# A change to a kernel

A Trainium2 kernel in raw Bass. Each change is traced through the code before it is run; then its result is given, and at the end why.

## The inputs

From the reference program:

~~~python
kernel_name = 'mk_gnn_preln_d4_gnn_r8_d1b5dc'
~~~

The reference program's inputs, by name, type and shape:

~~~text
x: float32 [384, 1024]
src: int32 [6144]
dst: int32 [6144]
edge_type_5: int32 [6144]
edge_type_8: int32 [6144]
edge_weight: float32 [6144]
L0_gnn_edge_type_weights: float32 [4]
L0_gnn_wq: float32 [1024, 1024]
L0_gnn_bq: float32 [1024]
L0_gnn_wk: float32 [1024, 1024]
L0_gnn_bk: float32 [1024]
L0_gnn_wv: float32 [1024, 1024]
L0_gnn_bv: float32 [1024]
L0_gnn_wiq: float32 [1024, 1024]
L0_gnn_biq: float32 [1024]
L0_gnn_wik: float32 [1024, 1024]
L0_gnn_bik: float32 [1024]
L0_gnn_wiv: float32 [1024, 1024]
L0_gnn_biv: float32 [1024]
L0_gnn_wo: float32 [1024, 1024]
L0_gnn_bo: float32 [1024]
L1_gnn_weight: float32 [8, 1024, 1024]
L1_gnn_root: float32 [1024, 1024]
L1_gnn_bias: float32 [1024]
L1_gnn_w_gate: float32 [2048, 1024]
L1_gnn_b_gate: float32 [1024]
L2_gnn_W_self0: float32 [1024, 1024]
L2_gnn_W_neigh0: float32 [1024, 1024]
L2_gnn_b0: float32 [1024]
L2_gnn_W_self1: float32 [1024, 1024]
L2_gnn_W_neigh1: float32 [1024, 1024]
L2_gnn_b1: float32 [1024]
L3_gnn_bias: float32 [1024]
~~~

## The kernel

This version passes the check below. Parts that the changes do not touch are left out, as marked.

~~~python
from contextlib import ExitStack
import concourse.bass as bass
from concourse import mybir
ALU = mybir.AluOpType
ACT = mybir.ActivationFunctionType
AX = mybir.AxisListType
F32 = mybir.dt.float32
F32R = mybir.dt.float32r
I32 = mybir.dt.int32
P = 128
RING = 4
EPS = 1e-5
MASKED = -1e30
def need(eng, sem, value):
    if not (isinstance(value, int) and value <= 0):
        eng.wait_ge(sem, value)
class Chain:
    def __init__(self, eng, sem):
        self.eng, self.sem, self.n = eng, sem, 0
    def __call__(self, instruction):
        self.n = self.n + 1
        instruction.then_inc(self.sem, 1)
        self.eng.wait_ge(self.sem, self.n)
def build(nc, x, src, dst, et5, et8, ew, etw, wq, bq, wk, bk, wv, bv, wiq, biq, wik, bik, wiv, biv,
          wo, bo, rel_w, root, bias1, w_gate, b_gate, w_self0, w_neigh0, b0, w_self1, w_neigh1, b1,
          bias3, out):
    N, D = x.shape
    E = src.shape[0]
    R = rel_w.shape[0]
    H = 16
    DH = D // H
    NT = N // P
    KT = D // P
    EC = E // P
    HALF = D // 2
# ... lines 36 to 42 stand in the diff
    with ctx:
        def sb(name, shape, dt, scope=ctx):
            return scope.enter_context(nc.sbuf_tensor(name, shape, dt))
        def sem(name):
            return ctx.enter_context(nc.semaphore(name))
        xres = sb("xres", [P, NT, D], F32)
# ... lines 49 to 65 stand in the diff
        edge_val = sb("edge_val", [P, EC], F32)
        type_val = sb("type_val", [P, EC], F32)
        weight_sum = sb("weight_sum", [P, EC], F32)
        cell = sb("cell", [P, 3, EC], I32)
        brow = sb("brow", [P, D], F32)
        bcol = sb("bcol", [P, 7 * KT], F32)
        b_in = sb("b_in", [7 * KT, P], F32)
        stats = sb("stats", [P, NT, 2, 6], F32)
        mv = sb("mv", [P, NT, 2], F32)
        std = sb("std", [P, NT, 1], F32)
        rstd = sb("rstd", [P, NT, 1], F32)
        shift = sb("shift", [P, NT, 1], F32)
        epsc = sb("epsc", [P, 1], F32)
        raw = [sb(f"raw{i}", [P, D], F32) for i in range(RING)]
        whi = [sb(f"whi{i}", [P, KT, P], F32R) for i in range(RING)]
        wlo = [sb(f"wlo{i}", [P, KT, P], F32R) for i in range(RING)]
        wt = [xres[:, i, :] for i in range(2)]
        wt_tiles = [w.rearrange("p (c f o) -> p f c o", c=4, f=KT) for w in wt]
        whi_row = [w[:, :, :].rearrange("p k n -> p (k n)") for w in whi]
# ... lines 85 to 104 left out
        sc = xres[:, :, :].rearrange("p t d -> p (t d)")[:, 0:2 * NT * N].rearrange(
            "p (b t n) -> p b t n", b=2, t=NT)
        y_t = brow[:, 0:2 * N].rearrange("p (b n) -> p b n", b=2)
        with ExitStack() as scope:
# ... lines 109 to 115 left out
            u = sb("u", [P, NT, D], F32, scope)
            w3 = [sb(f"w3_{s}", [P, NT, N], F32R, scope) for s in ("hi", "lo")]
# ... lines 118 to 131 stand in the diff
            start_turned start_hi start_lo bcol_made
            half_stats_made var_ready std_ready shift_ready h_ready
            turned turn_hi turn_lo
            tile_turned weight_turned w_hi w_lo w_used out_hi out_lo
# ... lines 136 to 141 left out
            mid_ready x_based x_done w3_hi w3_lo out_based out_psum out_done
            vec_chain pool_chain sum_ready inv_made held_vec held_pool""".split()
        S = {n: sem(n) for n in names}
# ... lines 145 to 150 stand in the diff
        T_WO = 6 * KT
        T_ROOT = 7 * KT
# ... lines 153 to 165 left out
        START = ((0, 0, KT), (1, 0, KT), (2, 0, KT // 2), (2, KT // 2, KT))
        def start_block(nt, k0, k1):
            return ps[:, 2 + 2 * nt + k0 // 4:2 + 2 * nt + k1 // 4, :].rearrange("p b (k n) -> p (b k) n", n=P)
        H_FIRST = (3, 7, 13, 21, 25)
        H_ALL = (4, 10, 16, 22, 25)
        KEY, REL_KEY, KEY_T, TYPE = range(4)
        def use_of_slot(g, j):
# ... lines 173 to 178 stand in the diff
            return not isinstance(i, int) or i * 4 + o < H
        def is_head(i, o, n):
            return isinstance(i, int) and i * 4 + o == n
        block = ctx.enter_context(nc.Block())
# ... lines 183 to 193 stand in the diff
                              rows_d[s // R, s % R * CHUNKS * P:(s % R + 1) * CHUNKS * P].partition_broadcast(P))\
                   .then_inc(rows_in[s % RING], 16)
            def weight_rows(r):
                for f, row in enumerate((rows_d[0], ew)):
                    s = 2 * R + 2 * r + f
                    sp_.wait_ge(S["rows_free"], s - RING + 1)
                    sp_.dma_start(rows_b[:, s % RING, :], row[r * CHUNKS * P:(r + 1) * CHUNKS * P]
                                  .partition_broadcast(P)).then_inc(rows_in[s % RING], 16)
            def relation_counts(r):
# ... lines 203 to 205 left out
                sp_.dma_start(rel_r[:, r % 2, :, :].bitcast(F32), plane(count_d, r)).then_inc(rel_in[r % 2], 16)
            def load(t0, rows_of, n):
                def four(i4):
                    for s in range(RING):
                        t = t0 + i4 + s
                        if t0 >= T_ROOT + RING:
                            sp_.wait_ge(S["w_lo"], t - RING + 1)
# ... lines 213 to 224 left out
            def load_in_pieces(g, of_tile, before):
                for j in range(KT):
                    before(g * KT + j)
                    need(sp_, S["tile_turned"], g * KT + j - RING + 1)
# ... lines 229 to 232 left out
            def tables(t):
                if t == 1:
                    sp_.wait_ge(S["edge_rows"], 1)
                    sp_.dma_start(rows_d.rearrange("f (c p) -> c f p", p=P), e_row[:, KEY:REL_KEY + 1, :])\
                       .then_inc(S["rows_stored"], 16)
                if t == 2:
# ... lines 239 to 249 stand in the diff
                if t % 3 == 0 and 2 <= t // 3 < R + 2:
                    sp_.dma_start(plane(count_d, t // 3 - 2), zeros).then_inc(S["tables_zeroed"], 16)
                if t == 3 * (R + 2):
                    sp_.dma_start(plane(weight_d, 0), zeros).then_inc(S["weights_zeroed"], 16)
            for g, w in enumerate((wq, wk, wv)):
                load_in_pieces(g, w.rearrange("(c j o) (b f) -> j b o c f", c=4, j=KT, b=PIECES), tables)
            def stage_q(i, o):
                r0 = DH * (o % 2)
                need(sp_, S["scores_ready"], (i * 4 + (o - 1)) * NT)
# ... lines 259 to 261 left out
            for g, w in enumerate((wiq, wik, wiv)):
                if g == 2:
                    sp_.wait_ge(S["q_cleared"], 4)
                    sp_.wait_ge(S["out_lo"], O_CREDIT + 4 * KT)
                    stage_q(0, 0)
# ... lines 267 to 273 stand in the diff
                sp_.dma_start(v_st[:, o % 2, :, :, :].bitcast(F32),
                              v_rows[:, :, :, bass.ds((i * 2 + o) * P, P)].bitcast(F32))\
# ... lines 276 to 283 left out
            for o in range(2, 4):
                stage_q(3, o)
# ... lines 286 to 292 stand in the diff
            weight_rows(1)
            load(T_ROOT + RING, lambda i: root[bass.ds((i + RING) * P, P), :], 1)
            def load_relation(r):
                for k in range(KT):
# ... lines 297 to 300 left out
                    sp_.wait_ge(S["w_lo"], t - RING + 1)
                    sp_.dma_start(raw[k % RING][:, :], rel_w[r, P * k:P * k + P, :]).then_inc(raw_in[k % RING], 16)
            for r in range(R):
# ... lines 304 to 311 stand in the diff
                sp_.wait_ge(S["out_based"], nt + 1)
                sp_.dma_start(out.rearrange("(t p) d -> p t d", p=P)[:, nt, N:D],
# ... lines 314 to 320 left out
        def _(pe):
            pe.wait_ge(S["ident_made"], 2)
            pe.wait_ge(S["edge_rows"], 1)
# ... lines 324 to 331 stand in the diff
                    mm = pe.transpose(ps[:, 6 + y % 2, P * nt:P * nt + P],
                                      source[:, nt, P * f:P * f + P], ident[:, :])
                mm.then_inc(S["turned"], 1)
            def turn_weight(g, j):
                pe.wait_ge(raw_in[j % RING], use_of_slot(g, j))
                if j >= 2:
                    pe.wait_ge(S["w_lo"], g * KT + (j - 1))
                for k in range(KT):
                    mm = pe.transpose(ps[:, 4 - 2 * (j % 2) + k // 4, P * (k % 4):P * (k % 4) + P],
                                      raw[j % RING][:, P * k:P * k + P], ident[:, :])
                mm.then_inc(S["weight_turned"], 1)
            def column_tile(g, j, a):
                pe.wait_ge(S["w_lo"], g * KT + (j + 1))
                i = 0
                for k in range(KT):
                    for stationary, moving in ((whi, 0), (whi, 1), (wlo, 0)):
                        mm = pe.matmul(ps[:, j % 2, 0:N], stationary[j % RING][:, k, :],
# ... lines 349 to 351 left out
            for n, (nt, k0, k1) in enumerate(START):
                pe.wait_ge(S["h_ready"], n + 1)
                for k in range(k0, k1):
# ... lines 355 to 362 stand in the diff
                    if last and j >= KT - 2:
# ... lines 364 to 371 left out
            def turn_v(m):
                for s in range(2):
                    need(pe, (S["v_hi"], S["v_lo"])[s], m)
                    for f in range(KT):
                        mm = pe.transpose(ps[:, 4 + 2 * s + f // 4, P * (f % 4):P * (f % 4) + P],
                                          acts[:, 2, s, f, P * m:P * m + P].bitcast(F32), ident[:, :])
# ... lines 378 to 414 left out
            pe.wait_ge(S["w_lo"], T_WO + 2)
# ... lines 416 to 428 left out
            pe.wait_ge(S["head_lo"], O_CREDIT + H)
            pe.wait_ge(S["scores_read"], H * NT)
# ... lines 431 to 453 left out
            def row_block(t, slot, stationary, k, first=False, bank_free=None):
                pe.wait_ge(S["w_lo"], t + 1)
# ... lines 456 to 460 left out
            def last_two_blocks(t, one, two, two_ready):
                pe.wait_ge(S["w_lo"], t + 2)
# ... lines 463 to 564 left out
            for nt in range(NT):
                i = 0
                for k in range(NT):
                    for a, w in ((0, 0), (0, 1), (1, 0)):
                        mm = pe.matmul(ps[:, nt, 0:N], h_t[a][:, k, P * nt:P * nt + P], w3[w][:, k, :],
                                       start=i == 0, stop=i == 3 * NT - 1)
                        i += 1
# ... lines 572 to 587 stand in the diff
            def norm_relu(n, nt, target, parts):
                act.wait_ge(S["shift_ready"], NT * n + nt + 1)
                for part in parts:
                    act.activation(target[:, nt, part], xres[:, nt, part], ACT.Relu, bias=shift[:, nt, :],
                                   scale=rstd[:, nt, :]).then_inc(S["h_ready"], 1)
            def turned_high(y, target):
                act.wait_ge(S["turned"], y + 1)
                act.activation(target, ps[:, 6 + y % 2, 0:N], ACT.Copy).then_inc(S["turn_hi"], 1)
            def layer_norm(n, target, parts, y0=None):
                norm_std(n, 0)
                norm_relu(n, 0, target, parts[:1])
                norm_std(n, 1)
                norm_std(n, 2)
# ... lines 601 to 608 left out
            def norm_relu_0(nt, k0, k1):
                act.wait_ge(S["shift_ready"], nt + 1)
                act.activation(h0[:, nt, :].rearrange("p (f b i) -> p b f i", f=KT, b=4)[:, :, k0:k1],
                               xres[:, nt, :].rearrange("p (b f i) -> p b f i", f=KT, b=4)[:, :, k0:k1],
                               ACT.Relu, bias=shift[:, nt, :], scale=rstd[:, nt, :]).then_inc(S["h_ready"], 1)
            def start_high(n):
                nt, k0, k1 = START[n]
                act.wait_ge(S["start_turned"], n + 1)
# ... lines 617 to 636 stand in the diff
                act.activation(whi[j % RING][:, :, :].rearrange("p f (c o) -> p f c o", c=4), wt_tiles[j % 2],
                               ACT.Copy).then_inc(S["w_hi"], 1)
            def column_high(g, j):
# ... lines 640 to 642 left out
                act.activation(whi[j % RING][:, :, :],
                               ps[:, b:b + 2, :].rearrange("p b (k n) -> p (b k) n", n=P), ACT.Copy)\
                   .then_inc(S["w_hi"], 1)
            def row_high(t, slot, use):
                act.wait_ge(raw_in[slot], use)
                act.wait_ge(S["w_used"], t + 1)
# ... lines 649 to 659 stand in the diff
                        column_high(g + 1, j + 2 - KT)
                    else:
                        tile_high(g, j + 2)
                    act.wait_ge(S["w_used"], g * KT + (j + 1 + W_CREDIT))
                    act.activation(acts[:, a, 0, j, :], ps[:, j % 2, 0:N], ACT.Identity,
                                   bias=bcol[:, bass.ds(g * KT + j, 1)]).then_inc(S["out_hi"], 1)
# ... lines 666 to 670 left out
            def exps(i, o):
                for nt in range(NT):
                    act.wait_ge(S["scores_read"], (i * 4 + o) * NT + (nt + 1))
                    act.activation(sc[:, o % 2, nt, :], sc[:, o % 2, nt, :], ACT.Exp, scale=-1.0,
                                   bias=nmax[:, o % 2, nt:nt + 1],
                                   accum_out=rsum[:, o % 2, nt:nt + 1]).then_inc(S["exp_ready"], 1)
            def head(i, o):
                for m in range(NT):
                    act.wait_ge(S["probs_turned"], (i * 4 + o) * NT + (m + 1))
                    act.wait_ge(S["pv_done"], i * 4 + (o - 1 + PV_CREDIT))
                    act.activation(pt[0][:, o % 2, m, :], ps[:, NT + m, 0:N], ACT.Copy).then_inc(S["pt_hi"], 1)
# ... lines 682 to 702 left out
            act.wait_ge(S["probs_turned"], H * NT)
            act.dma_start(xres[:, :, :], x.rearrange("(t p) d -> p t d", p=P)).then_inc(S["x_in"], 16)
            head_out(3, 3)
            for j in range(KT):
# ... lines 707 to 712 left out
                act.activation(y_t[:, j % 2, :], ps[:, j % 2, 0:N], ACT.Identity,
                               bias=bcol[:, T_WO + j:T_WO + j + 1]).then_inc(S["y_evacuated"], 1)
            def bias_row(b, last_use, count):
                act.wait_ge(S[last_use], count)
                act.dma_start(brow[:, :], b.partition_broadcast(P)).then_inc(S["brow_in"], 16)
            def row_parts(n):
                for nt in range(NT):
# ... lines 720 to 724 left out
                    act.activation(h_row[0][:, nt, :], h[:, nt, :], ACT.Copy).then_inc(S["row_hi"], 1)
            def mean_high(q, k):
                act.wait_ge(S["agg_read"], q * (KT + 1) + (k + 2))
                act.activation(mean[0][:, k % 2, :], mean_f[:, k % 2, :], ACT.Copy).then_inc(S["mean_hi"], 1)
# ... lines 729 to 769 left out
            for nt in range(NT):
                for f in range(2):
                    half = slice(HALF * f, HALF * f + HALF)
# ... lines 773 to 775 left out
            turned_high(Y_MID, h_t[0][:, 0, :])
# ... lines 777 to 783 stand in the diff
            for f in range(NT):
                turned_high(Y_H3 + f, h_t[0][:, f, :])
        @block.vector
        def _(dve):
            link = Chain(dve, S["vec_chain"])
# ... lines 789 to 792 left out
            dve.sem_inc(S["mean_lo"], 1)
# ... lines 794 to 803 stand in the diff
                dve.wait_ge(S["half_stats_made"], 2 * NT * n + (NT + nt + 1 if n == 1 else 2 * nt + 2))
# ... lines 805 to 809 left out
            def norm_shift(n, nt):
                dve.wait_ge(S["std_ready"], NT * n + nt + 1)
                link(dve.reciprocal(rstd[:, nt, :], std[:, nt, :]))
                dve.scalar_tensor_tensor(shift[:, nt, :], mv[:, nt, 0:1], -1.0, rstd[:, nt, :], ALU.mult, ALU.mult)\
                   .then_inc(S["shift_ready"], 1)
            def layer_norm(n, complete):
                complete(0, lambda: None)
                complete(1, lambda: norm_shift(n, 0))
                complete(2, lambda: None)
                norm_shift(n, 1)
                norm_shift(n, 2)
            def start_stats(nt):
                dve.wait_ge(x_part[nt], 16)
                norm_stats(0, nt)
            start_stats(0)
            dve.wait_ge(S["edges_in"], 16 * 4)
            dve.scalar_tensor_tensor(e_row[:, KEY, :], e_in[:, 0, :], float(N), e_in[:, 1, :], ALU.mult, ALU.add)\
               .then_inc(S["key_made"], 1)
            dve.scalar_tensor_tensor(e_row[:, KEY_T, :], e_in[:, 1, :], float(N), e_in[:, 0, :], ALU.mult, ALU.add)
            dve.tensor_copy(e_row[:, TYPE, :], e_in[:, 3, :])
# ... lines 830 to 861 stand in the diff
                    dve.sem_inc(S["rows_free"], 1)
            def turned_low(y, target, hi):
                dve.wait_ge(S["turn_hi"], y + 1)
                dve.tensor_tensor(target, ps[:, 6 + y % 2, 0:N], hi.bitcast(F32), ALU.subtract).then_inc(S["turn_lo"], 1)
            def turn_tile(g, j):
                need(dve, S["w_lo"], g * KT + (j - 1))
                dve.wait_ge(raw_in[j % RING], use_in_pieces(g, j))
                dve.transpose(wt[j % 2], raw[j % RING][:, :]).then_inc(S["tile_turned"], 1)
            def tile_low(g, j):
                dve.wait_ge(S["w_hi"], g * KT + (j + 1))
                dve.tensor_tensor(wlo[j % RING][:, :, :].rearrange("p f (c o) -> p f c o", c=4), wt_tiles[j % 2],
                                  whi[j % RING][:, :, :].bitcast(F32).rearrange("p f (c o) -> p f c o", c=4),
                                  ALU.subtract).then_inc(S["w_lo"], 1)
            def column_low(g, j):
                dve.wait_ge(S["w_hi"], g * KT + (j + 1))
                b = 4 - 2 * (j % 2)
                dve.tensor_tensor(wlo[j % RING][:, :, :],
                                  ps[:, b:b + 2, :].rearrange("p b (k n) -> p (b k) n", n=P),
                                  whi[j % RING][:, :, :].bitcast(F32), ALU.subtract).then_inc(S["w_lo"], 1)
            def start_low(n):
                nt, k0, k1 = START[n]
                dve.wait_ge(S["start_hi"], n + 1)
                dve.tensor_tensor(acts[:, 0, 1, k0:k1, P * nt:P * nt + P], start_block(nt, k0, k1),
                                  acts[:, 0, 0, k0:k1, P * nt:P * nt + P].bitcast(F32), ALU.subtract)\
# ... lines 886 to 902 stand in the diff
                   .then_inc(S["w_lo"], 1)
            def eight_tiles(g, a, last=False):
                for j in range(KT):
# ... lines 906 to 909 left out
                    else:
                        tile_low(g, j + 2)
# ... lines 912 to 914 left out
                    dve.scalar_tensor_tensor(acts[:, a, 1, j, :], ps[:, j % 2, 0:N], bcol[:, bass.ds(g * KT + j, 1)],
                                             acts[:, a, 0, j, :].bitcast(F32), ALU.add, ALU.subtract)\
# ... lines 917 to 919 left out
            dve.wait_ge(S["mask_in"], 16)
            def score_max(i, o):
                for nt in range(NT):
# ... lines 923 to 925 left out
                    dve.tensor_tensor_reduce(sc[:, o % 2, nt, :], ps[:, nt, 0:N], mask[:, nt, :], -SCALE, 3e38,
                                             ALU.add, ALU.min, nmax[:, o % 2, nt:nt + 1]).then_inc(S["scores_read"], 1)
# ... lines 928 to 930 left out
            def normalise(i, o):
                invert_sum(i, o, NT - 1)
                dve.wait_ge(S["sum_inverted"], (i * 4 + (o + 1)) * NT)
                dve.tensor_scalar(sc[:, o % 2, NT - 1, :], sc[:, o % 2, NT - 1, :], rinv[:, o % 2, NT - 1:NT],
                                  None, ALU.mult).then_inc(S["probs_by_vec"], 1)
            def head(i, o):
                for m in range(NT):
# ... lines 938 to 943 left out
                    dve.tensor_tensor(pt[1][:, o % 2, m, :], ps[:, NT + m, 0:N], pt[0][:, o % 2, m, :].bitcast(F32),
                                      ALU.subtract).then_inc(S["pt_lo"], 1)
# ... lines 946 to 959 left out
            for m in range(NT):
                dve.wait_ge(S["v_turned"], 2 * m + 2)
                dve.tensor_copy(v_rows[:, 1, m, :], ps[:, 6:8, :].rearrange("p b n -> p (b n)")).then_inc(S["v_lo"], 1)
# ... lines 963 to 996 left out
            def read_counts(q):
                dve.wait_ge(S["agg_ready"], q * (KT + 1) + 1)
                dve.tensor_scalar(cnt[:, :], ps[:, 6, 0:N], 1.0, None, ALU.max).then_inc(S["agg_read"], 1)
# ... lines 1000 to 1009 left out
            def sum_weights(r, i, j):
                c = r * CHUNKS + j
                if j == 0:
                    for f in range(2):
# ... lines 1014 to 1021 stand in the diff
                    dve.sem_inc(S["rows_free"], 2)
            def relation(q, t0, last, i=None):
                for k in range(KT):
# ... lines 1025 to 1028 left out
                    if i is not None and k < CHUNKS:
# ... lines 1030 to 1096 left out
            add_bias(2, T_S1 - 1, h, "mid_ready")
            turned_low(Y_MID, h_t[1][:, 0, :], h_t[0][:, 0, :])
# ... lines 1099 to 1105 stand in the diff
            def summed(nt, meanwhile):
                sum_of(3, T_END - 1, nt)
                for f in range(2):
                    half = slice(HALF * f, HALF * f + HALF)
                    dve.tensor_tensor(xres[:, nt, half], xres[:, nt, half], ps[:, 2 * nt + f, :], ALU.add)\
# ... lines 1111 to 1119 left out
            for nt in range(NT):
                dve.wait_ge(S["out_psum"], nt + 1)
                dve.wait_ge(S["out_based"], nt + 1)
                dve.tensor_tensor(u[:, nt, 0:N], u[:, nt, 0:N], ps[:, nt, 0:N], ALU.add).then_inc(S["out_done"], 1)
        @block.gpsimd
        def _(pool):
            link = Chain(pool, S["pool_chain"])
            pool.memset(ident[:, :], 0.0).then_inc(S["ident_made"], 1)
            pool.wait_ge(S["ident_made"], 1)
            pool.affine_select(out=ident[:, :], in_=ident[:, :], compare_op=ALU.not_equal, fill=1.0, base=0,
                               pattern=[[-1, P]], channel_multiplier=1).then_inc(S["ident_made"], 1)
# ... lines 1131 to 1148 stand in the diff
                                        ALU.is_equal, ALU.mult))
                link(pool.tensor_tensor(type_val[:, :], type_val[:, :], edge_val[:, :], ALU.add))
            def cells(i, f, piece):
                cs = slice(piece * CHUNKS, (piece + 1) * CHUNKS)
# ... lines 1153 to 1173 stand in the diff
                    pool.memset(q_st[r0:r0 + DH, a, o, :].bitcast(F32), 0.0).then_inc(S["q_cleared"], 1)
# ... lines 1175 to 1184 stand in the diff
                    hold(pool)
                    pool.tensor_scalar(sc[:, o % 2, nt, :], sc[:, o % 2, nt, :], rinv[:, o % 2, nt:nt + 1],
                                       None, ALU.mult).then_inc(S["probs_by_pool"], 1)
# ... lines 1188 to 1196 stand in the diff
                    pool.tensor_tensor(h_row[1][:, nt, :], h[:, nt, :], h_row[0][:, nt, :].bitcast(F32), ALU.subtract)\
                        .then_inc(S["row_lo"], 1)
            def mean_low(q, k):
                pool.wait_ge(S["mean_hi"], q * KT + (k + 1))
                pool.tensor_tensor(mean[1][:, k % 2, :], mean_f[:, k % 2, :], mean[0][:, k % 2, :].bitcast(F32),
                                   ALU.subtract).then_inc(S["mean_lo"], 1)
            def count_in(r, nt):
# ... lines 1204 to 1208 left out
                pool.tensor_tensor(total_r[:, nt, :], total_r[:, nt, :].bitcast(F32),
                                   rel_r[:, r % 2, nt, :].bitcast(F32), ALU.add).then_inc(S["total_made"], 1)
            def add_weights(c):
# ... lines 1212 to 1221 stand in the diff
            pool.wait_ge(S["weights_zeroed"], 16)
            mean_low(0, 0)
            for r in range(R):
                for k in range(KT):
# ... lines 1226 to 1229 left out
                    if k < CHUNKS:
                        add_weights(r * CHUNKS + k)
            for nt in range(NT):
                link(pool.tensor_tensor(xres[:, nt, :], xres[:, nt, :], h[:, nt, :], ALU.add))
            pool.wait_ge(S["brow_in"], 16 * 2)
            for nt in range(NT):
                pool.wait_ge(S["u_tanh"], nt + 1)
                link(pool.tensor_tensor(u[:, nt, :], u[:, nt, :], h[:, nt, :], ALU.subtract))
                link(pool.tensor_tensor(h[:, nt, :], u[:, nt, :], brow[:, :], ALU.mult))
                pool.tensor_tensor(xres[:, nt, :], xres[:, nt, :], h[:, nt, :], ALU.add).then_inc(S["gate_sum"], 1)
            pool.wait_ge(S["gate_sum"], NT)
            for nt in range(NT - 1):
                pool.wait_ge(S["gate_product"], 2 * nt + 2)
                pool.tensor_tensor(xres[:, nt, :], xres[:, nt, :], h[:, nt, :], ALU.add).then_inc(S["x_gated"], 1)
# ... lines 1244 to 1248 left out
            for nt in range(NT):
                pool.tensor_tensor(xres[:, nt, :], xres[:, nt, :], brow[:, :], ALU.add).then_inc(S["x_based"], 1)
# ... lines 1251 to 1253 left out
            for nt in range(NT):
                pool.wait_ge(S["x_done"], 2 * nt + 2)
                pool.tensor_tensor(u[:, nt, :], xres[:, nt, :], brow[:, :], ALU.add).then_inc(S["out_based"], 1)
# ... lines 1257 to 1278 left out
~~~

## The check

Each version is built for the chip and then run in the instruction-level simulator with its race detector on. The run must end, and the outputs must be finite and agree with the reference within bounds. A version can fail by a data race, a semaphore race, a deadlock, NaN or inf, wrong values, a read of memory that it has not written, or a refusal by the build. The simulator fills memory that was never written with NaN and refuses most reads of bytes that still belong to an earlier tile.

## Change 1, to the kernel above

~~~diff
--- before.py
+++ after.py
@@ -36,7 +36,9 @@
     SCALE = float(DH) ** -0.5
     CHUNKS = EC // R
     LATER = 8.0 * P
-    LAG = 30
+    GROUP = 2
+    LAG = 38
+    LEFT = 8
     assert N == NT * P and D == KT * P and E == EC * P and DH == 64 and EC == R * CHUNKS
     PIECES = P // 32
     ctx = ExitStack()
@@ -49,17 +51,16 @@
         ident = sb("ident", [P, P], F32)
         ones_r = sb("ones_r", [P, P], F32R)
         total_r = sb("total_r", [P, NT, N], F32R)
-        sparse_w = sb("sparse_w", [P, NT, N], F32)
         mask = sb("mask", [P, NT, N], F32)
         rel_r = sb("rel_r", [P, 2, NT, N], F32R)
         rows_b = sb("rows_b", [P, RING, CHUNKS * P], F32)
         e_col = sb("e_col", [P, 4, EC], F32)
-        spare_i = sb("spare_i", [P, 2], I32)
+        spare_i = sb("spare_i", [P, 2, EC], I32)
         etw_b = sb("etw_b", [P, 4], F32)
         sp = sb("sp", [P, 6, 4], F32)
-        spare = sb("spare", [P, 2], F32)
-        order = sb("order", [P, P], F32)
-        same = sb("same", [P, 2, P], F32)
+        spare = sb("spare", [P, 2, EC], F32)
+        order = sb("order", [P, (2 * GROUP - 1) * P], F32)
+        same = sb("same", [P, 2, GROUP * P], F32)
         met = sb("met", [P, 2, EC], F32)
         moved = sb("moved", [P, 3, EC], F32)
         picked = sb("picked", [P, 3, CHUNKS], F32)
@@ -118,14 +119,14 @@
         u_t = [a[:, :, :].rearrange("p t d -> p (t d)").rearrange("p (k n) -> p k n", k=KT)
                for a in h_row]
         rows_d = nc.dram_tensor("rows_d", (2, E), F32, kind="Internal").ap()
-        mask_d = nc.dram_tensor("mask_d", (N * N + P, 1), F32, kind="Internal").ap()
-        count_d = nc.dram_tensor("count_d", (R * N * N + P, 1), F32, kind="Internal").ap()
-        weight_d = nc.dram_tensor("weight_d", (N * N + P, 1), F32, kind="Internal").ap()
+        mask_d = nc.dram_tensor("mask_d", (N * N + GROUP * P, 1), F32, kind="Internal").ap()
+        count_d = nc.dram_tensor("count_d", (R * N * N + GROUP * P, 1), F32, kind="Internal").ap()
+        weight_d = nc.dram_tensor("weight_d", (N * N + GROUP * P, 1), F32, kind="Internal").ap()
         def plane(table, r):
             return table[r * N * N:(r + 1) * N * N, 0].rearrange("(t p n) -> p t n", p=P, n=N)
         ps = ctx.enter_context(nc.psum_tensor("ps", [P, 8, 512], F32))
         names = """x_in edges_in etw_in bcol_in brow_in out_stored
-            rows_stored mask_based tables_zeroed weights_zeroed mask_in weight_in mask_scattered counts_added weights_added
+            rows_stored mask_based tables_zeroed weights_zeroed mask_in weight_in
             ident_made order_made spare_made zeros_made ones_made mask_base_made
             key_made edge_rows edges_turned edge_cols edges_moved met_made rows_free
             sp_max sp_exp sp_ln sp_made type_val_made weight_sums total_made
@@ -145,6 +146,9 @@
         raw_in = [sem(f"raw_in{i}") for i in range(RING)]
         q_staged = [sem(f"q_staged_{s}") for s in ("even", "odd")]
         rows_in = [sem(f"rows_in{i}") for i in range(RING)]
+        mask_scattered = [sem(f"mask_scattered{q}") for q in range(GROUP)]
+        counts_added = [sem(f"counts_added{q}") for q in range(GROUP)]
+        weights_added = [sem(f"weights_added{q}") for q in range(GROUP)]
         rel_in = [sem(f"rel_in{i}") for i in range(2)]
         x_part = [sem(f"x_part{nt}") for nt in range(NT)]
         v_staged = [sem(f"v_staged_{s}") for s in ("even", "odd")]
@@ -173,6 +177,13 @@
             return (g * (KT // RING) + (j // RING + 1)) * 16 + (PIECES - 1) * 16 * (T_WO // RING)
         def use_in_pieces(g, j):
             return (g * (KT // RING) + (j // RING + 1)) * 16 * PIECES
+        def landed(eng, signals, c):
+            for q in range(GROUP):
+                need(eng, signals[q], 16 * ((c - q + GROUP - 1) // GROUP))
+        def others(c):
+            g = c // GROUP % (CHUNKS // GROUP)
+            return slice(GROUP * P * g, GROUP * P * (g + 1)), slice(P * (GROUP - 1 - c % GROUP),
+                                                                    P * (2 * GROUP - 1 - c % GROUP))
         def hold(eng):
             eng.sem_inc(S["held_vec"] if eng is nc.vector else S["held_pool"], 1)
         def exists(i, o):
@@ -183,11 +194,10 @@
         @block.sync
         def _(sp_):
             x_rows = x.rearrange("(t p) d -> p t d", p=P)
-            sp_.dma_start(xres[:, 0, :], x_rows[:, 0, :]).then_inc(x_part[0], 16)
+            for nt in range(NT):
+                sp_.dma_start(xres[:, nt, :], x_rows[:, nt, :]).then_inc(x_part[nt], 16)
             for f, field in enumerate((src, dst)):
                 sp_.dma_start(e_in[:, f, :], field.rearrange("(c p) -> c p", p=P)).then_inc(S["edges_in"], 16)
-            for nt in range(1, NT):
-                sp_.dma_start(xres[:, nt, :], x_rows[:, nt, :]).then_inc(x_part[nt], 16)
             def key_rows(s):
                 need(sp_, S["rows_free"], s - RING + 1)
                 sp_.dma_start(rows_b[:, s % RING, :],
@@ -239,11 +249,11 @@
                     sp_.wait_ge(S["rows_stored"], 16)
                     key_rows(0)
                     key_rows(1)
-                    sp_.wait_ge(S["mask_base_made"], 1 + NT)
-                    sp_.dma_start(plane(mask_d, 0), mask[:, :, :]).then_inc(S["mask_based"], 16)
                 if t == 4:
                     key_rows(2)
                     key_rows(3)
+                    sp_.wait_ge(S["mask_base_made"], 1 + NT)
+                    sp_.dma_start(plane(mask_d, 0), mask[:, :, :]).then_inc(S["mask_based"], 16)
                     sp_.wait_ge(S["zeros_made"], 1)
                 if t % 3 == 2 and RING <= t // 3 + 1 < 2 * R:
                     key_rows(t // 3 + 1)
@@ -267,7 +277,7 @@
                     stage_q(0, 1)
                 load_in_pieces(g + 3, w.rearrange("(j c o) (b f) -> j b o c f", j=KT, c=4, b=PIECES), tables)
             load(T_WO, rows(wo), 1)
-            sp_.wait_ge(S["mask_scattered"], 16 * EC)
+            landed(sp_, mask_scattered, EC)
             sp_.dma_start(mask[:, :, :], plane(mask_d, 0)).then_inc(S["mask_in"], 16)
             def stage_v(i, o):
                 sp_.wait_ge(S["pv_done"], i * 4 + (2 * o - 3 + 1 + PV_CREDIT))
@@ -286,7 +296,7 @@
                 stage_v(3, o - 2)
             load(T_WO + RING, lambda i: wo[bass.ds((i + RING) * P, P), :], 1)
             load(T_ROOT, rows(root), 1)
-            sp_.wait_ge(S["counts_added"], 16 * EC)
+            landed(sp_, counts_added, EC)
             relation_counts(0)
             relation_counts(1)
             weight_rows(0)
@@ -304,8 +314,8 @@
                 load_relation(r)
             load(T_GX, lambda i: w_gate[bass.ds(i * P + D, P), :], KT // RING)
             load(T_GU, rows(w_gate), KT // RING)
-            sp_.wait_ge(S["weights_added"], 16 * EC)
-            sp_.dma_start(sparse_w[:, :, :], plane(weight_d, 0)).then_inc(S["weight_in"], 16)
+            landed(sp_, weights_added, EC)
+            sp_.dma_start(mask[:, :, :], plane(weight_d, 0)).then_inc(S["weight_in"], 16)
             for t0, w in ((T_S0, w_self0), (T_N0, w_neigh0), (T_S1, w_self1), (T_N1, w_neigh1)):
                 load(t0, rows(w), KT // RING)
             for nt in range(NT):
@@ -324,8 +334,6 @@
             for f in range(4):
                 mm = pe.transpose(ps[:, 0, EC * f:EC * f + EC], e_row[:, f, :], ident[0:EC, 0:EC])
             mm.then_inc(S["edges_turned"], 1)
-            pe.wait_ge(S["bcol_in"], 16 * 7)
-            pe.transpose(ps[:, 1, 0:7 * KT], b_in[:, :], ident[0:7 * KT, 0:7 * KT]).then_inc(S["edges_turned"], 1)
             def turn(y, source, f):
                 need(pe, S["turn_lo"], y - 1)
                 for nt in range(NT):
@@ -355,8 +363,9 @@
                     mm = pe.transpose(ps[:, 2 + 2 * nt + k // 4, P * (k % 4):P * (k % 4) + P],
                                       h0[:, nt, P * k:P * k + P], ident[:, :])
                 mm.then_inc(S["start_turned"], 1)
+            pe.wait_ge(S["bcol_in"], 16 * 7)
+            pe.transpose(ps[:, 0, N:N + 7 * KT], b_in[:, :], ident[0:7 * KT, 0:7 * KT]).then_inc(S["bcol_made"], 1)
             pe.wait_ge(S["edge_cols"], 1)
-            pe.wait_ge(S["bcol_made"], 1)
             pe.wait_ge(S["start_lo"], len(START))
             def eight_tiles(g, a, last=False):
                 for j in range(KT):
@@ -572,16 +581,16 @@
                 mm.then_inc(S["out_psum"], 1)
         @block.scalar
         def _(act):
-            act.dma_start(etw_b[:, :], etw.partition_broadcast(P)).then_inc(S["etw_in"], 16)
             for f, field in ((2, et8), (3, et5)):
                 act.dma_start(e_in[:, f, :], field.rearrange("(c p) -> c p", p=P)).then_inc(S["edges_in"], 16)
+            act.wait_ge(S["ones_made"], 1)
+            act.activation(std[:, 0, :], epsc[:, :], ACT.Sqrt).then_inc(S["ones_made"], 1)
+            act.dma_start(etw_b[:, :], etw.partition_broadcast(P)).then_inc(S["etw_in"], 16)
             for g, b in enumerate((bq, bk, bv, biq, bik, biv, bo)):
                 act.dma_start(b_in[KT * g:KT * g + KT, :].rearrange("j (c o) -> j c o", c=4) if g < 3
                               else b_in[KT * g:KT * g + KT, :],
                               b.rearrange("(c j o) -> j c o", c=4, j=KT) if g < 3
                               else b.rearrange("(j p) -> j p", p=P)).then_inc(S["bcol_in"], 16)
-            act.wait_ge(S["ones_made"], 2)
-            act.activation(ones_r[:, :], same[:, 0, :], ACT.Copy).then_inc(S["ones_made"], 1)
             def norm_std(n, nt):
                 act.wait_ge(S["var_ready"], NT * n + nt + 1)
                 act.activation(std[:, nt, :], mv[:, nt, 1:2], ACT.Sqrt, bias=epsc[:, 0:1]).then_inc(S["std_ready"], 1)
@@ -617,20 +626,6 @@
                 act.activation(acts[:, 0, 0, k0:k1, P * nt:P * nt + P], start_block(nt, k0, k1), ACT.Copy)\
                    .then_inc(S["start_hi"], 1)
             HALVES = [slice(0, HALF), slice(HALF, D)]
-            act.wait_ge(S["sp_max"], 1)
-            act.activation(sp[:, 3, :], sp[:, 2, :], ACT.Exp, scale=-1.0).then_inc(S["sp_exp"], 1)
-            act.wait_ge(S["sp_exp"], 1)
-            act.activation(sp[:, 4, :], sp[:, 3, :], ACT.Ln, bias=1.0).then_inc(S["sp_ln"], 1)
-            norm_std(0, 0)
-            norm_std(0, 1)
-            norm_relu_0(*START[0])
-            norm_std(0, 2)
-            norm_relu_0(*START[1])
-            start_high(0)
-            norm_relu_0(*START[2])
-            norm_relu_0(*START[3])
-            act.wait_ge(S["edges_turned"], 2)
-            act.activation(bcol[:, :], ps[:, 1, 0:7 * KT], ACT.Copy).then_inc(S["bcol_made"], 1)
             def tile_high(g, j):
                 act.wait_ge(S["tile_turned"], g * KT + (j + 1))
                 act.wait_ge(S["w_used"], g * KT + (j + 1))
@@ -649,11 +644,28 @@
                 act.activation(whi_row[slot], raw[slot][:, :], ACT.Copy).then_inc(S["w_hi"], 1)
             def row_high_at(t):
                 row_high(t, t % RING, use_of_slot(t // KT, t % KT))
+            act.wait_ge(S["ones_made"], 3)
+            norm_std(0, 0)
+            norm_relu_0(*START[0])
+            norm_std(0, 1)
+            norm_relu_0(*START[1])
+            start_high(0)
+            norm_std(0, 2)
+            norm_relu_0(*START[2])
+            norm_relu_0(*START[3])
+            tile_high(0, 0)
             start_high(1)
-            tile_high(0, 0)
             start_high(2)
             start_high(3)
+            act.wait_ge(S["sp_max"], 1)
+            act.activation(sp[:, 3, :], sp[:, 2, :], ACT.Exp, scale=-1.0).then_inc(S["sp_exp"], 1)
+            act.wait_ge(S["sp_exp"], 1)
+            act.activation(sp[:, 4, :], sp[:, 3, :], ACT.Ln, bias=1.0).then_inc(S["sp_ln"], 1)
             tile_high(0, 1)
+            act.activation(ones_r[:, :], same[:, 0, 0:P], ACT.Copy).then_inc(S["ones_made"], 1)
+            act.wait_ge(S["bcol_made"], 1)
+            act.activation(bcol[:, :], ps[:, 0, N:N + 7 * KT], ACT.Copy).then_inc(S["bcol_made"], 1)
+            act.wait_ge(S["bcol_made"], 2)
             def eight_tiles(g, a, last=False):
                 for j in range(KT):
                     if last and j >= KT - 2:
@@ -777,7 +789,7 @@
             turned_high(Y_MID + 1, h_t[0][:, 1, :])
             own_product(2, T_S1, R + 1)
             act.wait_ge(S["weight_in"], 16)
-            act.activation(w3[0][:, :, :], sparse_w[:, :, :], ACT.Copy).then_inc(S["w3_hi"], 1)
+            act.activation(w3[0][:, :, :], mask[:, :, :], ACT.Copy).then_inc(S["w3_hi"], 1)
             relation(R + 1, T_N1, True)
             bias_row(bias3, "x_based", NT)
             layer_norm(3, h, [slice(0, N)])
@@ -794,10 +806,6 @@
             dve.sem_inc(S["weight_sums"], S_CREDIT)
             dve.memset(epsc[:, :], EPS).then_inc(S["ones_made"], 1)
             dve.memset(same[:, 0, :], 1.0).then_inc(S["ones_made"], 1)
-            dve.wait_ge(S["etw_in"], 16)
-            link(dve.tensor_scalar(sp[:, 0, :], etw_b[:, :], 0.0, None, ALU.max))
-            link(dve.tensor_scalar(sp[:, 1, :], etw_b[:, :], -1.0, None, ALU.mult))
-            dve.tensor_tensor(sp[:, 2, :], etw_b[:, :], sp[:, 1, :], ALU.max).then_inc(S["sp_max"], 1)
             def half_stats(nt, f):
                 dve.bn_stats(stats[:, nt, f, :], xres[:, nt, HALF * f:HALF * f + HALF]).then_inc(S["half_stats_made"], 1)
             def var_of(n, nt):
@@ -830,32 +838,27 @@
             dve.wait_ge(S["key_made"], 1)
             dve.scalar_tensor_tensor(e_row[:, REL_KEY, :], e_in[:, 2, :], float(N * N), e_row[:, KEY, :],
                                      ALU.mult, ALU.add).then_inc(S["edge_rows"], 1)
+            norm_shift(0, 0)
             start_stats(1)
-            norm_shift(0, 0)
-            dve.wait_ge(S["sp_ln"], 1)
-            link(dve.tensor_tensor(sp[:, 5, :], sp[:, 0, :], sp[:, 4, :], ALU.add))
-            dve.tensor_scalar(sp[:, 5, :], sp[:, 5, :], 1.0 / SCALE, None, ALU.mult).then_inc(S["sp_made"], 1)
-            start_stats(2)
-            norm_shift(0, 1)
             dve.wait_ge(S["edges_turned"], 1)
             dve.tensor_copy(e_col[:, :, :], ps[:, 0, 0:4 * EC].rearrange("p (f c) -> p f c", f=4))\
                .then_inc(S["edge_cols"], 1)
+            norm_shift(0, 1)
+            dve.wait_ge(S["etw_in"], 16)
+            link(dve.tensor_scalar(sp[:, 0, :], etw_b[:, :], 0.0, None, ALU.max))
+            link(dve.tensor_scalar(sp[:, 1, :], etw_b[:, :], -1.0, None, ALU.mult))
+            dve.tensor_tensor(sp[:, 2, :], etw_b[:, :], sp[:, 1, :], ALU.max).then_inc(S["sp_max"], 1)
+            start_stats(2)
             norm_shift(0, 2)
-            dve.wait_ge(S["ident_made"], 2)
-            dve.wait_ge(S["mask_base_made"], 1)
-            dve.wait_ge(S["sp_made"], 1)
-            for nt in range(NT):
-                block_of = mask[:, nt, P * nt:P * nt + P]
-                dve.scalar_tensor_tensor(block_of, ident[:, :], sp[:, 5, 3:4], block_of, ALU.mult, ALU.add)\
-                   .then_inc(S["mask_base_made"], 1)
             def meet(n):
                 s, j = divmod(n, CHUNKS)
                 f, c = divmod(n, EC)
                 if j == 0:
                     dve.wait_ge(rows_in[s % RING], 16 * (s // RING + 1))
                 need(dve, S["met_made"], n - 1)
-                dve.scalar_tensor_tensor(same[:, n % 2, :], rows_b[:, s % RING, P * j:P * j + P],
-                                         e_col[:, KEY + f, c:c + 1], order[:, :], ALU.is_equal, ALU.mult,
+                cols, later = others(c)
+                dve.scalar_tensor_tensor(same[:, n % 2, :], rows_b[:, s % RING, cols],
+                                         e_col[:, KEY + f, c:c + 1], order[:, later], ALU.is_equal, ALU.mult,
                                          accum_out=met[:, f, c:c + 1]).then_inc(S["met_made"], 1)
                 if j == CHUNKS - 1:
                     dve.wait_ge(S["met_made"], n + 1)
@@ -886,17 +889,24 @@
                    .then_inc(S["start_lo"], 1)
             dve.wait_ge(S["h_ready"], 1)
             turn_tile(0, 0)
-            start_low(0)
-            start_low(1)
-            tile_low(0, 0)
-            start_low(2)
-            start_low(3)
+            for n in range(len(START)):
+                start_low(n)
             dve.wait_ge(S["h_ready"], len(START))
             turn_tile(0, 1)
             turn_tile(0, 2)
             tile_low(0, 1)
+            dve.wait_ge(S["sp_ln"], 1)
+            link(dve.tensor_tensor(sp[:, 5, :], sp[:, 0, :], sp[:, 4, :], ALU.add))
+            dve.tensor_scalar(sp[:, 5, :], sp[:, 5, :], 1.0 / SCALE, None, ALU.mult).then_inc(S["sp_made"], 1)
+            dve.wait_ge(S["ident_made"], 2)
+            dve.wait_ge(S["mask_base_made"], 1)
+            dve.wait_ge(S["sp_made"], 1)
+            for nt in range(NT):
+                block_of = mask[:, nt, P * nt:P * nt + P]
+                dve.scalar_tensor_tensor(block_of, ident[:, :], sp[:, 5, 3:4], block_of, ALU.mult, ALU.add)\
+                   .then_inc(S["mask_base_made"], 1)
             dve.wait_ge(S["order_made"], 2)
-            dve.wait_ge(S["ones_made"], 3)
+            dve.wait_ge(S["ones_made"], 4)
             def row_low(t, slot):
                 dve.wait_ge(S["w_hi"], t + 1)
                 dve.tensor_tensor(wlo_row[slot], raw[slot][:, :], whi_row[slot].bitcast(F32), ALU.subtract)\
@@ -1014,8 +1024,9 @@
                         dve.wait_ge(rows_in[2 * i + f], 16 * (2 * R // RING) + (r * 8 - 8 * i + 16))
                 dve.wait_ge(S["weight_sums"], c + 1)
                 col = bass.ds(c, 1)
-                dve.scalar_tensor_tensor(same[:, j % 2, :], rows_b[:, 2 * i, P * j:P * j + P], e_col[:, KEY, col],
-                                         rows_b[:, 2 * i + 1, P * j:P * j + P], ALU.is_equal, ALU.mult,
+                cols, _ = others(j)
+                dve.scalar_tensor_tensor(same[:, j % 2, :], rows_b[:, 2 * i, cols], e_col[:, KEY, col],
+                                         rows_b[:, 2 * i + 1, cols], ALU.is_equal, ALU.mult,
                                          accum_out=weight_sum[:, col]).then_inc(S["weight_sums"], 1)
                 if j == CHUNKS - 1:
                     dve.wait_ge(S["weight_sums"], c + 1 + S_CREDIT)
@@ -1099,7 +1110,7 @@
             turned_low(Y_MID + 1, h_t[1][:, 1, :], h_t[0][:, 1, :])
             own_product(2, T_S1, R + 1)
             dve.wait_ge(S["w3_hi"], 1)
-            dve.tensor_tensor(w3[1][:, :, :], sparse_w[:, :, :], w3[0][:, :, :].bitcast(F32), ALU.subtract)\
+            dve.tensor_tensor(w3[1][:, :, :], mask[:, :, :], w3[0][:, :, :].bitcast(F32), ALU.subtract)\
                .then_inc(S["w3_lo"], 1)
             relation(R + 1, T_N1, True)
             dve.wait_ge(S["x_based"], NT)
@@ -1131,18 +1142,24 @@
             pool.memset(total_r[:, :, :].bitcast(F32), 0.0).then_inc(S["zeros_made"], 1)
             pool.memset(order[:, :], 1.0).then_inc(S["order_made"], 1)
             pool.wait_ge(S["order_made"], 1)
-            pool.affine_select(out=order[:, :], in_=order[:, :], compare_op=ALU.is_ge, fill=LATER, base=0,
-                               pattern=[[-1, P]], channel_multiplier=1).then_inc(S["order_made"], 1)
-            link(pool.iota(spare_i[:, 0:1], pattern=[[0, 1]], base=N * N, channel_multiplier=1))
-            link(pool.iota(spare_i[:, 1:2], pattern=[[0, 1]], base=R * N * N, channel_multiplier=1))
-            link(pool.tensor_copy(spare[:, :], spare_i[:, :]))
+            pool.affine_select(out=order[:, :], in_=order[:, :], compare_op=ALU.is_ge, fill=LATER, base=(GROUP - 1) * P,
+                               pattern=[[-1, (2 * GROUP - 1) * P]], channel_multiplier=1)\
+                .then_inc(S["order_made"], 1)
+            for i in range(2):
+                link(pool.iota(spare_i[:, i, :], pattern=[[0, EC // GROUP], [P, GROUP]],
+                               base=(1, R)[i] * N * N, channel_multiplier=1))
+            link(pool.tensor_copy(spare[:, :, :], spare_i[:, :, :]))
             link(pool.memset(mask[:, :, :], MASKED / SCALE))
             pool.affine_select(out=mask[:, :, :], in_=mask[:, :, :], compare_op=ALU.not_equal, fill=0.0, base=0,
                                pattern=[[-P, NT], [1, N]], channel_multiplier=-1).then_inc(S["mask_base_made"], 1)
-            pool.wait_ge(S["sp_made"], 1)
             pool.wait_ge(S["edge_cols"], 1)
             for i, (f, of) in enumerate(((KEY, 0), (REL_KEY, 1), (KEY_T, 0))):
-                link(pool.tensor_scalar(moved[:, i, :], e_col[:, f, :], spare[:, of:of + 1], None, ALU.subtract))
+                link(pool.tensor_tensor(moved[:, i, :], e_col[:, f, :], spare[:, of, :], ALU.subtract))
+            pool.wait_ge(S["w_hi"], 1)
+            pool.tensor_tensor(wlo[0][:, :, :].rearrange("p f (c o) -> p f c o", c=4), wt_tiles[0],
+                               whi[0][:, :, :].bitcast(F32).rearrange("p f (c o) -> p f c o", c=4),
+                               ALU.subtract).then_inc(S["w_lo"], 1)
+            pool.wait_ge(S["sp_made"], 1)
             link(pool.tensor_scalar(type_val[:, :], e_col[:, TYPE, :], 0.0, sp[:, 5, 3:4], ALU.is_equal, ALU.mult))
             for t in range(1, 5):
                 link(pool.tensor_scalar(edge_val[:, :], e_col[:, TYPE, :], float(t), sp[:, 5, t - 1:t],
@@ -1153,21 +1170,25 @@
                 pool.wait_ge(S["met_made"], f * EC + (piece + 1) * CHUNKS)
                 link(pool.tensor_scalar(picked[:, i, :], met[:, f, cs], LATER, None, ALU.is_lt))
                 link(pool.tensor_tensor(picked[:, i, :], picked[:, i, :], moved[:, i, cs], ALU.mult))
-                link(pool.tensor_scalar(cell[:, i, cs], picked[:, i, :], spare[:, i % 2:i % 2 + 1], None, ALU.add))
+                link(pool.tensor_tensor(picked[:, i, :], picked[:, i, :], spare[:, i % 2, cs], ALU.add))
+                link(pool.tensor_copy(cell[:, i, cs], picked[:, i, :]))
             def scatter_mask(c):
-                need(pool, S["mask_scattered"], 16 * c)
+                if c % GROUP == 0:
+                    landed(pool, mask_scattered, c)
                 pool.indirect_dma_start(mask_d, bass.IndirectOffsetOnAxis(ap=cell[:, 0, c:c + 1], axis=0),
-                                        type_val[:, c:c + 1], None).then_inc(S["mask_scattered"], 16)
-                if c % CHUNKS == CHUNKS - 2 and c + 2 < EC:
+                                        type_val[:, c:c + 1], None).then_inc(mask_scattered[c % GROUP], 16)
+                if c % CHUNKS == CHUNKS - GROUP - 1 and c + GROUP + 1 < EC:
                     cells(0, 0, c // CHUNKS + 1)
             def add_counts(c):
                 if c == 0:
                     pool.wait_ge(S["tables_zeroed"], 16 * R)
                 if c % CHUNKS == 0:
                     cells(1, 1, c // CHUNKS)
-                need(pool, S["counts_added"], 16 * c)
+                if c % GROUP == 0:
+                    landed(pool, counts_added, c)
                 pool.indirect_dma_start(count_d, bass.IndirectOffsetOnAxis(ap=cell[:, 1, c:c + 1], axis=0),
-                                        met[:, 1, c:c + 1], None, compute_op=ALU.add).then_inc(S["counts_added"], 16)
+                                        met[:, 1, c:c + 1], None, compute_op=ALU.add)\
+                    .then_inc(counts_added[c % GROUP], 16)
             for o in range(2):
                 for a in range(2):
                     r0 = DH * (1 - o)
@@ -1175,10 +1196,14 @@
                     pool.wait_ge(S["q_cleared"], 2 * o + a + 1)
             cells(0, 0, 0)
             pool.wait_ge(S["mask_based"], 16)
-            for c in range(EC):
-                scatter_mask(c)
+            for c in range(0, EC, GROUP):
+                for q in range(GROUP):
+                    scatter_mask(c + q)
                 if c >= LAG:
-                    add_counts(c - LAG)
+                    for q in range(GROUP):
+                        add_counts(c - LAG + q)
+            for c in range(EC - LAG, EC - LEFT):
+                add_counts(c)
             def normalise(i, o):
                 for nt in range(NT - 1):
                     pool.wait_ge(S["sum_inverted"], (i * 4 + o) * NT + (nt + 1))
@@ -1188,9 +1213,8 @@
             for i in range(H // 4):
                 for o in range(4):
                     normalise(i, o)
-                    add_counts(EC - LAG + i * 4 + o)
-            for c in range(EC - LAG + H, EC):
-                add_counts(c)
+                    if i * 4 + o < LEFT:
+                        add_counts(EC - LEFT + i * 4 + o)
             def row_parts(n):
                 for nt in range(NT):
                     pool.wait_ge(S["row_hi"], NT * n + nt + 1)
@@ -1212,10 +1236,11 @@
                 if c % CHUNKS == 0:
                     cells(2, 0, c // CHUNKS)
                 pool.wait_ge(S["weight_sums"], c + 1 + S_CREDIT)
-                need(pool, S["weights_added"], 16 * c)
+                if c % GROUP == 0:
+                    landed(pool, weights_added, c)
                 pool.indirect_dma_start(weight_d, bass.IndirectOffsetOnAxis(ap=cell[:, 2, c:c + 1], axis=0),
                                         weight_sum[:, c:c + 1], None, compute_op=ALU.add)\
-                    .then_inc(S["weights_added"], 16)
+                    .then_inc(weights_added[c % GROUP], 16)
             row_parts(0)
             for nt in range(NT):
                 pool.sem_inc(S["total_made"], 1)
~~~

### Trace

1. Hunks in order.
- Constants: GROUP=2, LAG 30→38, LEFT=8.
- SBUF: `sparse_w` removed; `spare_i`, `spare` widened to EC; `order` to 3P, `same` to 2P.
- DRAM tables get GROUP*P spare cells.
- Scatter semaphores become one per `c % GROUP`; helpers `landed`, `others`.
- Sync: x loads first, the mask store moves from t==2 to t==4, and the waits use `landed`; `weight_d` is loaded into `mask`.
- PE: the bias transpose moves from bank 1 to bank 0, columns N:N+7KT, after the START transposes; `pe.wait_ge(S["bcol_made"], 1)` goes.
- ACT: early Sqrt, `ones_made` renumbered, startup reordered, bcol copy after `tile_high(0, 1)`.
- `w3` reads `mask`.
- DVE: softplus pieces moved, `tile_low(0, 0)` removed, grouped comparison in `meet` and `sum_weights`.
- Pool: grouped iota, order and moved tables, `tile_low(0, 0)`, paired scatters, new distribution of `add_counts`.

2. Sizes. START names row tiles 0, 1, 2, so NT=3 and N=384. HALF fits one bank (512), so D=1024, KT=8. R is 8 by the kernel name. `4 * EC` must fit a bank; the constants 38 and 8 fit EC=48, CHUNKS=6, which follow from the printed input `src` of 6144 entries. SBUF loses 4608 bytes for `sparse_w` and gains about 3 KiB, so space shrinks.

3. Does the pair comparison pick the right writer? `order[p, col]` is 1 while 128 + p - col >= 0, otherwise 1024. For even c the slice is 128:384, so local l counts as later when l > p. For odd c it is 0:256, later when l > 128 + p. Both chunks of a pair leave exactly the last duplicate below LATER, with the group total as its sum. The other duplicates go to spare cell base + 128*(c%2) + p, inside N*N + 256. `sum_weights` sums over the same 256 keys. Values agree.

4. `landed` at c=0: both targets are 0. At c=2: q=0 gives 16*(3//2)=16, q=1 gives 16*(2//2)=16. At c=48: 384 each. Each semaphore has one DMA in flight, as the Trainium skill's DMA page asks of semaphores. Within a pair, two accumulates are in flight on one table; that page says another accumulate's write between read and write is lost when the bytes coincide. Step 3 makes the real cells distinct, and the spare ranges are distinct too. A detector that takes the whole table as destination would object; whether this one does is not shown.

5. Coverage of counts: c=38 issues 0 and 1; c=46 issues 8 and 9; the next loop gives 10..39; the heads give 40..47. Every chunk comes once. Chunk 36 now needs `met_made` >= 48+42=90 before `normalise(0, 0)`, and chunk 42 needs 96 after it. The calls to `meet` in the DVE's `eight_tiles` are left out. `key_rows(15)` is issued at t=44 behind `rows_free` >= 12, so most meets belong to the projections; no cycle is visible.

6. `ones_made`: epsc makes 1, same makes 2, both on the DVE. ACT waits for 1 before its own increment, so only the epsc memset can satisfy it. Then 3 needs all three, and `ones_r` makes 4, for which the DVE waits before `meet` overwrites `same`. Early Sqrt and `norm_std(0, 0)` both write `std[:,0,:]`; the wait for 3 separates them.

7. `w_lo` has a new incrementer, Pool. Can the DVE's increment come first and satisfy PE's wait for 1? The DVE runs `turn_tile(0, 2)` before `tile_low(0, 1)`, with `need(dve, S["w_lo"], 1)`. That closes the semaphore question and also keeps `wt[0]` whole until Pool has read it. Pool's wait for `w_hi` 1 follows only `edge_cols`; `tile_high(0, 0)` needs `tile_turned` 1, which needs `h_ready` 1. No loop back to Pool.

8. Softplus: ACT waits for `sp_max`, issued before `start_stats(2)`. The DVE waits for `sp_ln` after `tile_low(0, 1)`, whose `w_hi` 2 comes after `sp_ln` on ACT. Pool waits for `sp_made` after releasing `w_lo`. Sync at t==4 waits for `mask_base_made` 4, while tiles 0..3 are already issued and suffice for the DVE. No deadlock.

9. `mask` reuse: the `weight_d` load follows every `weights_added`, which follow DVE `weight_sums`, later in DVE order than `score_max`. `w3` reads after `weight_in`. Ordered.

10. Bank 0 at startup. The DVE copies `ps[:, 0, 0:4 * EC]` to `e_col`; PE later transposes biases into `ps[:, 0, N:N + 7 * KT]`, columns 384..439. Is the DVE read finished? PE first passes `h_ready` 4, which needs `shift_ready` 3, issued by the DVE after the copy on its FIFO queue. Ordered.

11. Next pair on bank 0: ACT's `act.activation(bcol[:, :], ps[:, 0, N:N + 7 * KT], ACT.Copy)` against `column_tile(0, 0)`, writing `ps[:, 0, 0:N]`. The matmul waits for `edge_cols` 1, `start_lo` 4 and `w_lo` 1. Trace them back: `start_lo` 4 needs `start_hi` 4; `w_lo` 1 needs `w_hi` 1. Both ACT increments precede `sp_exp`, `sp_ln`, `tile_high(0, 1)`, the `ones_r` copy and the bcol copy. Nothing printed makes PE wait for the second `bcol_made` increment; the line that did is removed. Lines 364-371 and 349-351 are left out, and the change does not touch them.

12. Do disjoint columns save it? No byte overlaps, and `start=True` clears bits, not data. The Trainium skill's PSUM page, however, says a TensorE write and a ScalarE read on the same bank and quadrant collide even at disjoint columns and must be guarded by bank. Both cover all four quadrants. In time, the 24 matmuls of tile 0 can run while ACT finishes the table functions and `tile_high(0, 1)`, so overlap is plausible. Matmul j=2 on bank 0 comes later, behind `w_lo` 3.

13. Remaining operands: Pool's iota with a two-dimensional pattern on a `[P, EC]` view supplies EC values (24*2); whether the builder wants equal ranks is not shown. Keys reach about 8*147456 < 2^24, exact in fp32. Pool's new subtraction touches SBUF only.

14. Weighing: arithmetic, counts and order of the regrouping hold. The one open pair is ACT's read of bank 0 against PE's first product in bank 0, unordered once the wait is gone; paired indirect DMAs on one table are a weaker second. Forecast: a data race in the form of a PSUM bank conflict, with doubt over whether the detector judges by bank or by bytes.

Verdict before the run: it fails with a data race (chance of passing: 42 in 100).

### Result

The version failed with a data race.

~~~text
PsumBankConflict: PSUM bank conflict (core 0): Activation READ(ps) and the earlier PE WRITE(ps) both use PSUM bank 0, partitions 0-31, and nothing orders them: the earlier instruction is PE instruction #49 and engine Activation is only synchronized with PE instructions through #29.
Prior Instruction I-1074 :  PE Matmult out=[dt.float32@ps_set:[[4096, 128], [1, 384]]] in=[dt.float32r@acts_set+5376:[[24576, 128], [1, 384]], dt.float32r@whi0_set+768:[[1024, 128], [1, 128]]] start_tensor_calc=False stop_tensor_calc=False tile_size=(128, 128) tile_position=(0, 0) 
Current Instruction I-5147 : ACT Activation wait:S[bcol_made]>=1 out=[dt.float32@bcol_set:[[56, 128], [1, 56]]] in=[dt.float32@ps_set+384:[[4096, 128], [1, 56]], 0, 1, 0] func=ActivationFunctionType.Copy  update:S[bcol_made]++1
~~~

## Trying a fix

Step 11 found this fault: PE Matmult I-1074 (#49) writes bank 0, columns 0 to 383, ahead of Activation I-5147, whose wait `bcol_made` >= 1 synchronizes it only through PE #29. PE must wait for the copy's own increment, `bcol_made` 2, before `column_tile`.

~~~diff
--- before.py
+++ after.py
@@ -367,4 +367,5 @@
             pe.transpose(ps[:, 0, N:N + 7 * KT], b_in[:, :], ident[0:7 * KT, 0:7 * KT]).then_inc(S["bcol_made"], 1)
             pe.wait_ge(S["edge_cols"], 1)
+            pe.wait_ge(S["bcol_made"], 2)
             pe.wait_ge(S["start_lo"], len(START))
             def eight_tiles(g, a, last=False):
~~~

The wait orders every projection product after the bias copy out of bank 0. It should close no cycle: the copy follows `sp_max`, `tile_turned` 2 and, for `tile_high(0, 1)`, `w_used` 2, which the left-out credit likely covers without a product. Count 2 cannot come early, since ACT waits for PE's increment first. The remaining risk is a hidden second fault, chiefly the paired indirect DMAs on one table; it is smaller than the evidence for a pass. Chance of passing: 77 in 100.

The patched version passed the check.

The run confirms that waiting for `bcol_made` 2 cures the conflict, though the patched version was not run on a chip. It gives up the overlap of the first product with ACT's softplus steps, `tile_high(0, 1)` and bias copy. The forecast guessed at the left-out credit; the run ended without a deadlock. Issuing the copy before ACT's `start_high(3)` would also order it, through `start_lo` 4; no run tested that.

## Why change 1 failed

The deciding rule is on the Trainium skill's PSUM page: two engines on one bank and quadrant need an order between them, even at disjoint columns. Before the change the bias transpose used bank 1, and `pe.wait_ge(S["bcol_made"], 1)` held PE until ACT's copy was complete. A chip would be harmed where the accesses overlap: that page measured error 1004 and mostly wrong read data.

The trace in hindsight. The forecast was right. Steps 11 and 12 decided it and hold.

The result settles step 14's doubt: the detector judges by bank, since columns 0 to 383 and 384 to 439 share no byte. The patched version keeps the paired indirect DMAs of step 4 and the iota of step 13, so the check accepts both; for the chip that settles nothing.

Steps 5 and 9 leaned on left-out calls to `meet`, `score_max` and `sum_weights`, and step 11 on left-out lines of `column_tile` and `eight_tiles`.

To carry over. When a change moves a small PSUM result into another bank and drops the producer's wait for its reader, list the next accesses that engines other than the reader make to that bank in the same quadrants. Check that each of them is ordered after the read's completion, whatever columns are used.
